# A change to a kernel

A Trainium2 kernel in raw Bass. Each change is traced through the code before it is run; then its result is given, and at the end why.

## The inputs

The reference program's inputs, by name, type and shape:

~~~text
L0_attn_hidden_states: float32 [16, 512, 256]
L0_attn_W_in: float32 [256, 1024]
L0_attn_conv_w: float32 [4, 512]
L0_attn_conv_b: float32 [512]
L0_attn_W_x: float32 [512, 48]
L0_attn_W_dt: float32 [16, 512]
L0_attn_b_dt: float32 [512]
L0_attn_A_log: float32 [512, 16]
L0_attn_D: float32 [512]
L0_attn_W_out: float32 [512, 256]
L0_ffn_w_gate: float32 [704, 256]
L0_ffn_w_up: float32 [704, 256]
L0_ffn_w_down: float32 [256, 704]
L1_attn_Wq: float32 [256, 256]
L1_attn_bq: float32 [256]
L1_attn_Wk: float32 [256, 256]
L1_attn_bk: float32 [256]
L1_attn_Wv: float32 [256, 256]
L1_attn_bv: float32 [256]
L1_attn_Wo: float32 [256, 256]
L1_attn_bo: float32 [256]
L1_ffn_base_w: float32 [256, 256]
L1_ffn_base_b: float32 [256]
L1_ffn_lora_A: float32 [256, 8]
L1_ffn_lora_B: float32 [8, 8, 256]
L1_ffn_router_w: float32 [8, 256]
L1_ffn_router_b: float32 [8]
~~~

## The kernel

This version passes the check below. Parts that the changes do not touch are left out, as marked.

~~~python
from contextlib import ExitStack
import numpy as np
import concourse.bass as bass
from concourse import mybir
F32 = mybir.dt.float32
BF16 = mybir.dt.bfloat16
I16 = mybir.dt.uint16
ALU = mybir.AluOpType
ACT = mybir.ActivationFunctionType
AX = mybir.AxisListType
P = 128
B, L, D = 16, 512, 256
T = L // P
KD = D // P
I = 704
IK = -(-I // P)
IL = I - (IK - 1) * P
QB = 16
DI = 512
C = DI // P
NS = 16
RK = 16
CONV = 4
H, HD = 16, 16
G = 4
J = H // G
E, R = 8, 8
EPS = 1e-5
MAGIC = 1.5 * 2.0 ** 22
BINADE = 2.0 ** 22 - 4.0
NUDGE = 1.0 + 2.0 ** -22
MASKED = -1e30
Q = 4
E8 = P // NS
ROUNDS = C * Q
PARTS = 2
WIDE = Q // PARTS
NU, ND, NX = 3, 2, 4
PIECES = ((0, 240), (240, 240), (480, 224))
PAIRS = ((0, 0), (0, 1), (0, 2), (1, 0), (1, 1), (2, 0))
POS = HD * len(PAIRS)
MAXROW = POS + 6
SROWS = MAXROW + 3
NPT = 8
SHARED = 2048 + NPT * 512 + 1024
FRONT = 1024 + 5 * I + IK * P
class Steps:
    def __init__(self, sem, names):
        self.sem, self.names, self.at = sem, names, 0
        self.index = {n: k + 1 for k, n in enumerate(names)}
        assert len(self.index) == len(names)
    def step(self, name):
        assert self.names[self.at] == name, (self.names[self.at], name)
        self.at = (self.at + 1) % len(self.names)
        return 1
    def after(self, run, name):
        return run * len(self.names) + self.index[name]
def after(start, steps):
    for t in steps:
        yield start + t
def weave(*threads):
    due = [next(t, None) for t in threads]
    while any(d is not None for d in due):
        k = min((d, k) for k, d in enumerate(due) if d is not None)[1]
        due[k] = next(threads[k], None)
def build(nc, a, out):
    with ExitStack() as ctx:
        def sb(name, shape, dt=F32):
            return ctx.enter_context(nc.sbuf_tensor(name, shape, dt))
        def pb(name):
            return ctx.enter_context(nc.psum_tensor(name, [P, 512], F32))
        def sem(name):
            return ctx.enter_context(nc.semaphore(name))
# ... lines 74 to 107 left out
        LAG = 2
        WORK = [(w, n) for step in range(B + LAG) for w, n in (("back", step - LAG), ("front", step), ("head", step)) if 0 <= n < B]
        FFNS = [e for e in WORK if e[0] != "head"]
        heads_before = lambda r: sum(w == "head" for w, _ in WORK[:WORK.index(FFNS[r])])
        class Norm:
            def __init__(self, tag, memory):
                self.stats = sb(f"stats_{tag}", [P, T, 6])
                self.mv = sb(f"mv_{tag}", [P, T, 2])
                self.var = sb(f"var_{tag}", [P, T])
                self.rstd = sb(f"rstd_{tag}", [P, T])
                self.hat = memory[:, 0:T * D].rearrange("p (t d) -> p t d", t=T)
                self.hat_t = memory[:, T * D:T * D + KD * L].rearrange("p (k l) -> p k l", k=KD)
                self.less, self.bias = sb(f"less_{tag}", [P, T]), sb(f"bias_{tag}", [P, T])
                self.dve = Steps(sem(f"norm_dve_{tag}"), [f"{s}{t}" for s in ("stats", "mv") for t in range(T)])
                self.pool = Steps(sem(f"norm_pool_{tag}"), ["less", "var", "rstd", "bias"])
                self.act = Steps(sem(f"norm_act_{tag}"), [f"hat{t}" for t in range(T)])
        nm, nr = Norm("m", sb("hats_m", [P, T * D + KD * L])), Norm("r", sb("hats_r", [P, T * D + KD * L]))
        QS = ["max", "scale", "nudged", "inverse", "scaled", "up", "down"]
        class Ffn:
            def __init__(self, tag, norm, memory, banks):
                def part(at, n):
                    return memory[:, at:at + n]
# ... lines 130 to 150 left out
            def bank(self, use):
                return self.banks[self.uses.index(use) % len(self.banks)]
        MB = [pb(f"m{n}") for n in range(2)]
        Y = pb("y")
        u = ctx.enter_context(nc.psum_tensor("u", [P, WIDE * L], F32))
        PG, PU, PD = [pb(n) for n in ("pg", "pu", "pd")]
        RB = [PG, PU, PD, Y]
        shared = sb("shared", [P, SHARED])
        front = sb("front", [P, FRONT])
        f = Ffn("m", nm, front, MB)
        def part(at, n):
            return shared[:, at:at + n]
        def fpart(at, n):
            return front[:, at:at + n].rearrange("p (b l) -> p b l", l=L)
# ... lines 165 to 176 left out
        gate = sb("gate", [P, 2, L])
        qh = part(0, 2 * G * L // 2).bitcast(BF16).rearrange("p (b g l) -> p b g l", b=2, g=G)
        kh = sb("kh", [P, 2, G, L], BF16)
        qk_parts = part(J * L + 2 * L, 3 * L).bitcast(BF16).rearrange("p (b w l) -> p b w l", b=2, w=3)
        va = sb("va", [P, T, H, HD + 1])
        mt = sb("mt", [P, T, G])
        mt_parts = sb("mt_parts", [P, T, 3, G], BF16)
        m_rows = sb("m_rows", [3 * G, L], BF16)
        pt = part(J * L, NPT * L).rearrange("p (n l) -> p n l", n=NPT)
        ot = part(J * L + NPT * L, L)
# ... lines 187 to 193 left out
        qk_scratch = nc.dram_tensor("qk_scratch", [4, 3, P, L], BF16, kind="Internal").ap()
        bc_scratch = nc.dram_tensor("bc_scratch", [B, 2 * NS, L], F32, kind="Internal").ap()
        dt_scratch = nc.dram_tensor("dt_scratch", [B, C, P, L], F32, kind="Internal").ap()
        dtx_scratch = nc.dram_tensor("dtx_scratch", [B, C, P, L], F32, kind="Internal").ap()
        xs_scratch = nc.dram_tensor("xs_scratch", [B, P, C, L], F32, kind="Internal").ap()
        gz_scratch = nc.dram_tensor("gz_scratch", [B, C, P, L], F32, kind="Internal").ap()
        loaded = sem("loaded")
        set_dve, set_act, set_pe, set_pool = sem("set_dve"), sem("set_act"), sem("set_pe"), sem("set_pool")
        x_loaded, stored = sem("x_loaded"), sem("stored")
        qk_saved, qk_loaded = [sem(f"qk_saved{u}") for u in range(2)], [sem(f"qk_loaded{b}") for b in range(2)]
        m_loaded = sem("m_loaded")
        bc_saved, bc_loaded = sem("bc_saved"), sem("bc_loaded")
        dt_saved, dtx_saved = [sem(f"dt_saved{b}") for b in range(2)], [sem(f"dtx_saved{b}") for b in range(2)]
# ... lines 207 to 209 left out
        PHASES = ["s0", "s1", "e0", "e1", "s2", "s3", "e2", "e3"]
        NG = T * len(PHASES) + 2
        def kind(k):
            if not 0 <= k < T * len(PHASES):
                return "", 0, 0
            return PHASES[k // T][0], int(PHASES[k // T][1]), k % T
        def units(w, t):
            n = min(G, L // ((t + 1) * P if w == "s" else L - t * P))
            return [(g, n) for g in range(0, G, n)]
        def scores_of(k):
            w, j, t = kind(k)
            return [f"{w}{j}{t}{g}" for g, _ in units(w, t)] if w else []
        def after_group(k):
            w2, j2, t2 = kind(k - 2)
            w1, j1, t1 = kind(k - 1)
            return ([f"ot{j2}"] if w2 == "e" and t2 == T - 1 else []) + ([f"p{j1}{t1}"] if w1 == "e" else []) + (
                [f"m{j1}"] if w1 == "s" and t1 == T - 1 else [])
        def act_after(k):
            w1, j1, t1 = kind(k - 1)
            return ([] if t1 < T - 1 else [f"m{j1}"] if w1 == "s" else [f"ot{j1}"] if w1 == "e" else [])
# ... lines 230 to 232 left out
        att_pe = Steps(sem("att_pe"), ["x0", "x1"] + [f"{w}{n}" for n in range(4) for w in ("qk", "rest", "last")] + [f"v{t}" for t in range(T)]
                       + [n for k in range(NG) for n in scores_of(k) + [f"{w}{g}" for w in after_group(k) for g in (range(G) if w[0] == "p" else [""])]]
                       + ["a0", "a1"] + [f"o{t}" for t in range(T)])
        att_act = Steps(sem("att_act"), ["x0", "x1"] + [n for n_ in range(4) for n in (f"one{n_}", f"two{n_}", f"three{n_}")]
                        + [n for k in range(NG) for n in (scores_of(k) if kind(k)[0] == "e" else []) + act_after(k)] + ["a0", "a1", "res0", "res1"])
        att_dve = Steps(sem("att_dve"), [f"v{t}" for t in range(T)]
# ... lines 239 to 248 left out
        scan_dve = Steps(sem("scan_dve"), [n for r in range(ROUNDS)
                                           for n in ([f"gate{r // Q - 1}"] if r >= Q and r % Q == 1 else []) + [f"{n}{r}{h}" for h in range(PARTS) for n in ("u", "scan")]]
                         + [f"gate{C - 1}"])
        scan_pool = Steps(sem("scan_pool"), [f"c{r}{h}" for r in range(ROUNDS) for h in range(PARTS)])
        CONVW = lambda tap, c: vec[:, tap * C + c:tap * C + c + 1]
        CONVB = lambda c: vec[:, 16 + c:17 + c]
        DSKIP = lambda c: vec[:, 20 + c:21 + c]
# ... lines 256 to 265 left out
        def blocks(ap):
            return ap.rearrange("p (n b) -> p n b", b=QB)
        def spread(ap, n):
            return ap.rearrange("p (n o) -> p n o", o=1).to_broadcast([P, n, QB])
        SET_QUANTISED = {"gate": 30, "up": 50, "down": 70}
        SET_DVE = 76
        n_loads = [0]
        SET_LOADS = 16 * (2 + 2 * len(PAIRS))
        block = ctx.enter_context(nc.Block())
        TILE_US = 10.5
        FFN_US = 41 + (T - 1) * TILE_US
        ATT_US = 107
        ATT_AT, LORA2_AT, BACK_US = 24, 24 + ATT_US, 48 + ATT_US
        ROUND_AT = lambda r: 13 + 11 * r
        HEAD_US, SCAN_US = 60, ROUND_AT(ROUNDS) + 26
        KEEP = {"a": 1, "back gu22": 5, "e230": 5, "lora0 x": 10, "s012": 3, "s122": 3, "s131": 3, "s230": 21, "sum1": 2, "sum10": 3,
                "sum11": 3, "sum12": 2, "sum2": 2, "sum3": 5, "sum6": 2, "sum7": 3, "sum9": 4}
        PERIOD = 298.94
        FRONT_PACE = (2.8, 5.6, 20.9, 31.3, 41.1, 54.7, 55.1, 57.3, 62.6, 82.7, 84.7, 87.1, 94.6, 98.1, 105.9, 112, 117.8, 118.3,
                      139.7, 148.3, 152.4, 170.9, 174.1, 186, 197.2, 207.7, 211.6, 215.4, 221.4, 223, 225.8, 234.2, 239.5, 253.7,
                      265.5, 270.3, 274.5, 283.4, 293.2, 293.9)
        SCAN_PACE = (273.6, 295.5, 309.3, 323.5, 333.5, 339.5, 340.3, 353, 361.4, 363.4, 383.7, 383.8, 395.6, 414.9, 417.5, 424.8,
                     430.4, 432.8, 444.3, 444.3, 451.2, 451.5, 466.3, 476.4, 482.2, 492.2, 504.2, 509.2, 513.7, 514, 541, 547.1,
                     558.8, 559.3, 567.4, 567.8, 569.2, 575, 612.5, 613.1)
        BACK_PACE = (705.5, 710.4, 713.1, 730.7, 732, 741.8, 744.9, 747.4, 754.9, 772.7, 783, 804.7, 817, 817.5, 817.9, 824,
                     835.9, 836.7, 837.5, 849, 856.4, 861, 866.6, 882.2, 888.9, 890.3, 892.8, 917.2, 918.6, 919.7, 921.4, 926.6,
                     953.6, 954.3, 955.8, 979.6, 1003.8, 1010.4, 1013.5, 1034.9)
        def GROUP_AT(k):
            return 24 + 2.2 * k
        att_events = [n for k in range(NG) for n in scores_of(k) + [w for w in after_group(k) if w[0] != "p"]]
        att_bank = {n: (PG, PU)[k % 2] for k, n in enumerate(att_events)}
        def heads(event, width, n):
            return att_bank[event][:, 0:n * width].rearrange("p (g l) -> p g l", g=n)
        def run(eng, ffn, head, scan, lora, attention):
            def first(step):
                for w, at in (("back", 0), ("front", FFN_US), ("head", 2 * FFN_US)):
                    n = step - LAG if w == "back" else step
                    if 0 <= n < B:
                        yield from after(at, head(n) if w == "head" else ffn(w == "front", FFNS.index((w, n)), WORK.index((w, n)), n))
            def second(i):
                yield from scan(i)
            def third(i):
                yield from lora(i, 2 * i, 3 * i)
                yield from after(ATT_AT, attention(i, 3 * i + 1))
                yield from after(LORA2_AT, lora(i, 2 * i + 1, 3 * i + 2))
            def paced(thread, length, pace, steps=B):
                grid = np.linspace(0, length, len(pace))
                for i in range(steps):
                    for t in thread(i):
                        yield PERIOD * i + np.interp(t, grid, pace)
            weave(paced(first, 2 * FFN_US + HEAD_US, FRONT_PACE, B + LAG), paced(second, SCAN_US, SCAN_PACE), paced(third, BACK_US, BACK_PACE))
        @block.sync
        def _(eng):
            def load(dst, src):
                n_loads[0] += 1
                eng.dma_start(dst, src).then_inc(loaded, 16)
# ... lines 322 to 354 left out
            def ffn(front, r, q, n):
                if front and n < B - 1:
                    yield FFN_US - 1
                    if n + 1 >= NX:
                        eng.wait_ge(stored, 16 * (n + 2 - NX))
                    eng.dma_start(xx[:, (n + 1) % NX, :, :], a["x"][n + 1].rearrange("(t p) d -> p t d", p=P)).then_inc(x_loaded, 16)
# ... lines 361 to 379 left out
                def load_gate(c):
                    n = C * i + c
                    if n >= 2:
                        eng.wait_ge(scan_dve.sem, scan_dve.after((n - 2) // C, f"gate{(n - 2) % C}"))
                    eng.wait_ge(gz_saved[c % 2], 16 * (2 * i + c // 2 + 1))
                    eng.dma_start(gate[:, n % 2, :], gz_scratch[i, c]).then_inc(gate_loaded[n % 2], 16)
                yield 0
                if i:
                    eng.wait_ge(scan_pool.sem, scan_pool.after(i - 1, f"c{ROUNDS - 1}{PARTS - 1}"))
                eng.wait_ge(bc_saved, 16 * (i + 1))
                for w in range(2):
                    eng.dma_start(bc[:, w, :], bc_scratch[i, w * NS:(w + 1) * NS].rearrange("s (o l) -> s o l", o=1).to_broadcast([NS, E8, L])
                                  ).then_inc(bc_loaded, 16)
                if i:
                    eng.wait_ge(scan_pe.sem, scan_pe.after(i - 1, f"o{T - 1}"))
                eng.wait_ge(xs_saved, 16 * (i + 1))
                eng.dma_start(skip[:, :, :], xs_scratch[i]).then_inc(skip_loaded, 16)
                for r in range(ROUNDS):
                    n, c = ROUNDS * i + r, r // Q
                    yield ROUND_AT(r) - 11
                    if n >= ND:
                        eng.wait_ge(scan_dve.sem, scan_dve.after((n - ND) // ROUNDS, f"scan{(n - ND) % ROUNDS}{PARTS - 1}"))
                    if r % Q == 0:
                        eng.wait_ge(dt_saved[c % 2], 64 * (2 * i + c // 2 + 1))
                        eng.wait_ge(dtx_saved[c % 2], 64 * (2 * i + c // 2 + 1))
                    def replicated(src):
                        rows = src[i, c].rearrange("(q e j) l -> q e (j l)", q=Q, j=Q)[r % Q]
                        return rows.rearrange("(o e) n -> o e n", o=1).to_broadcast([NS, E8, Q * L])
                    eng.dma_start(decay[:, n % ND, :], replicated(dt_scratch)).then_inc(decay_loaded[n % ND], 16)
                    yield ROUND_AT(r) - 10.9
                    if n >= NU:
                        eng.wait_ge(scan_pe.sem, scan_pe.after((n - NU) // ROUNDS, f"sum{(n - NU) % ROUNDS}"))
                    eng.dma_start(state[:, n % NU, :], replicated(dtx_scratch)).then_inc(state_loaded[n % NU], 16)
                    if r % Q == 2:
                        yield ROUND_AT(r) - 5
                        load_gate(c)
            def lora(i, r, q):
                if r % 2:
                    yield 23
                    eng.wait_ge(lora_act.sem, lora_act.after(r, "res1"))
                    eng.dma_start(out.rearrange("b (t p) d -> b p t d", p=P)[i], xx[:, i % NX, :, :]).then_inc(stored, 16)
            def attention(r, q):
                for n in range(4):
                    yield 13.2 + 2 * n
                    eng.wait_ge(att_act.sem, att_act.after(r, f"three{n}"))
                    eng.dma_start(qk_scratch[n].rearrange("w p l -> p w l"), qk_parts[:, n % 2, :, :]).then_inc(qk_saved[n // 2], 16)
                def load_set(j):
                    u, b, heads = j // 2, j % 2, slice(j * G, (j + 1) * G)
                    if j >= 2:
                        eng.wait_ge(att_pe.sem, att_pe.after(r, f"e{j - 2}{T - 1}0"))
                    else:
                        eng.wait_ge(qk_saved[u], 32 * (r + 1))
                    eng.dma_start(qh[POS:MAXROW, b, :, :].bitcast(I16), a["pos_q"][:, heads, :]).then_inc(qk_loaded[b], 16)
                    eng.dma_start(kh[POS:SROWS, b, :, :].bitcast(I16), a["pos_k"][:, heads, :]).then_inc(qk_loaded[b], 16)
                    if j >= 2:
                        eng.wait_ge(qk_saved[u], 32 * (r + 1))
                    for w, dst in enumerate((qh, kh)):
                        for n, pair in enumerate(PAIRS):
                            eng.dma_start(dst[n * HD:(n + 1) * HD, b, :, :],
                                          qk_scratch[2 * u + w, pair[w], b * G * HD:(b + 1) * G * HD, :].rearrange("(g c) l -> c g l", g=G)
                                          ).then_inc(qk_loaded[b], 16)
                def load_maxima(j):
                    eng.wait_ge(att_act.sem, att_act.after(r, f"m{j}"))
                    for w in range(3):
                        eng.dma_start(qh[MAXROW + w:MAXROW + w + 1, j % 2, :, :], m_rows[w * G:(w + 1) * G, :]).then_inc(m_loaded, 16)
                yield 20
                load_set(0)
                load_set(1)
                for k in range(NG):
                    w, j, t = kind(k - 1)
                    yield GROUP_AT(k) + 2.15
                    if w == "s" and t == T - 1:
                        load_maxima(j)
                    if w == "e" and t == T - 1 and j < 2:
                        load_set(j + 2)
            run(eng, ffn, head, scan, lora, attention)
            eng.wait_ge(stored, 16 * B)
        @block.gpsimd
        def _(eng):
            eng.memset(mhalf[:, :], -0.5)
            eng.memset(eps[:, :], EPS)
            eng.memset(ones[:, :], 1.0)
            eng.memset(one_row[:, :], 1.0)
            eng.memset(zero16[:, :], 0.0)
            eng.memset(gm[:, :, :], 1.0)
            eng.memset(w_x[:, :, RK:RK + 1], 0.0)
            eng.memset(va[:, :, :, :], 1.0).then_inc(set_pool, 1)
            def rstd(n, q):
                yield 3
                eng.wait_ge(n.dve.sem, n.dve.after(q, f"mv{T - 1}"))
                eng.tensor_scalar(n.less[:, :], n.mv[:, :, 0], -1.0, None, ALU.mult).then_inc(n.pool.sem, n.pool.step("less"))
                eng.tensor_tensor(n.var[:, :], n.mv[:, :, 1], eps[:, :], ALU.add).then_inc(n.pool.sem, n.pool.step("var"))
                eng.wait_ge(n.pool.sem, n.pool.after(q, "var"))
                eng.tensor_tensor(n.rstd[:, :], n.var[:, :], mhalf[:, :], ALU.pow).then_inc(n.pool.sem, n.pool.step("rstd"))
                eng.wait_ge(n.pool.sem, n.pool.after(q, "rstd"))
                eng.tensor_tensor(n.bias[:, :], n.less[:, :], n.rstd[:, :], ALU.mult).then_inc(n.pool.sem, n.pool.step("bias"))
            def ffn(front, r, q, n):
                yield from rstd(f.norm, q)
                for t in range(T):
                    yield 30.5 + TILE_US * t
                    eng.wait_ge(f.dve.sem, f.dve.after(r, f"down{t}"))
                    if t >= 2:
                        eng.wait_ge(f.pe.sem, f.pe.after(r, f"ht{t - 2}b"))
                    elif r:
                        eng.wait_ge(f.pe.sem, f.pe.after(r - 1, f"ht{T + t - 2}b"))
                    eng.tensor_tensor(blocks(f.hq[:, t % 2, :]), blocks(f.xn[:, 0:I]), spread(f.hsc[:, t % 2, :], I // QB), ALU.mult
                                      ).then_inc(f.pool.sem, f.pool.step(f"rescaled{t}"))
            def head(i):
                yield from rstd(nm, WORK.index(("head", i)))
            def scan(i):
                for r in range(ROUNDS):
                    n = ROUNDS * i + r
                    for h in range(PARTS):
                        yield ROUND_AT(r) + (9.0 * h + 9.0) / PARTS
                        st = state[:, n % NU, h * WIDE * L:(h + 1) * WIDE * L].rearrange("p (j l) -> p j l", j=WIDE)
                        if r == 0 and h == 0:
                            eng.wait_ge(bc_loaded, 32 * (i + 1))
                        m = r * PARTS + h + 1
                        eng.wait_ge(scan_dve.sem, scan_dve.after(i, f"u{m // PARTS}{m % PARTS}" if m < ROUNDS * PARTS else f"scan{r}{h}"))
                        eng.tensor_tensor(st, st, bc[:, 1:2, :].to_broadcast([P, WIDE, L]), ALU.mult
                                          ).then_inc(scan_pool.sem, scan_pool.step(f"c{r}{h}"))
            def lora(i, r, q):
                yield from rstd(nr, q)
            def attention(r, q):
                yield from rstd(nr, q)
            run(eng, ffn, head, scan, lora, attention)
        @block.scalar
        def _(eng):
            NL = 16 * n_loads[0]
# ... lines 509 to 545 left out
            def hats(n, q, x):
                yield 5
                eng.wait_ge(n.pool.sem, n.pool.after(q, "bias"))
                for t in range(T):
                    eng.activation(n.hat[:, t, :], x[:, t, :], ACT.Identity, bias=n.bias[:, t:t + 1], scale=n.rstd[:, t:t + 1]
                                   ).then_inc(n.act.sem, n.act.step(f"hat{t}"))
            def evac_hat(steps, run, pe, dst, banks):
                for k in range(KD):
                    eng.wait_ge(pe.sem, pe.after(run, f"x{k}"))
                    eng.activation(dst[:, k, :], banks[k][:, :], ACT.Copy).then_inc(steps.sem, steps.step(f"x{k}"))
            def ffn(front, r, q, n):
                x = xx[:, n % NX, :, :]
                if heads_before(r):
                    yield 4.9
                    for saved in dtx_saved:
                        eng.wait_ge(saved, 128 * heads_before(r))
                yield from hats(nm, q, x)
                yield 10.5
# ... lines 564 to 567 left out
                def tanh(t):
                    for p, (lo, width) in enumerate(PIECES):
                        yield 20.6 + p + TILE_US * t
                        eng.wait_ge(f.pe.sem, f.pe.after(r, f"gu{t}{p}"))
                        if t:
                            eng.wait_ge(f.dve.sem, f.dve.after(r, f"s{t - 1}{p}"))
                        elif r:
                            eng.wait_ge(f.dve.sem, f.dve.after(r - 1, f"s{T - 1}{p}"))
                        eng.activation(f.th[:, lo:lo + width], f.bank(f"gu{t}{p}")[:, 0:width], ACT.Tanh).then_inc(f.act.sem, f.act.step(f"th{t}{p}"))
# ... lines 577 to 656 left out
                            ins.then_inc(scan_act.sem, scan_act.step(f"decay{r}{j // WIDE}"))
                for b in range(2):
                    yield ROUND_AT(ROUNDS) + 9 + 5 * b
                    eng.wait_ge(scan_pe.sem, scan_pe.after(i, f"o{2 * b + 1}"))
                    eng.activation(xx[:, i % NX, 2 * b:2 * b + 2, :], Y[:, :].rearrange("p (t d) -> p t d", t=2), ACT.Copy
                                   ).then_inc(scan_act.sem, scan_act.step(f"res{b}"))
            def lora(i, r, q):
                yield from hats(nr, q, xx[:, i % NX, :, :])
                yield 9
                evac_hat(lora_act, r, lora_pe, nr.hat_t, (PU, PD))
                yield 12
                eng.wait_ge(lora_dve.sem, lora_dve.after(r, "less"))
                eng.activation(lx[:, :, :], lg[:, :, :], ACT.Exp).then_inc(lora_act.sem, lora_act.step("exp"))
                yield 16
                eng.wait_ge(lora_pe.sem, lora_pe.after(r, "gm"))
                eng.activation(gm_t, PU[0:E * R + 1, :], ACT.Copy).then_inc(lora_act.sem, lora_act.step("gm"))
                for b in range(2):
                    yield 19 + 2 * b
                    eng.wait_ge(lora_pe.sem, lora_pe.after(r, f"o{2 * b + 1}"))
                    eng.activation(xx[:, i % NX, 2 * b:2 * b + 2, :], (PD, PU)[b][:, :].rearrange("p (t d) -> p t d", t=2), ACT.Copy
                                   ).then_inc(lora_act.sem, lora_act.step(f"res{b}"))
            def attention(r, q):
                yield from hats(nr, q, xx[:, r % NX, :, :])
                yield 9
                evac_hat(att_act, r, att_pe, nr.hat_t, (PU, PD))
                for n in range(4):
                    for w, name in enumerate(("one", "two", "three")):
                        yield 11 + 2 * n + 0.8 * w
                        eng.wait_ge(att_pe.sem, att_pe.after(r, f"{('qk', 'rest', 'last')[w]}{n}"))
                        if w == 0:
                            if n >= 2:
                                eng.wait_ge(qk_saved[0], 32 * (r + 1))
                            elif r:
                                eng.wait_ge(qk_saved[1], 32 * r)
                        eng.activation(qk_parts[:, n % 2, w, :], (PG, PU)[n % 2][:, :], ACT.Identity, bias=bias_qk[:, n % 2, n // 2:n // 2 + 1]
                                       ).then_inc(att_act.sem, att_act.step(f"{name}{n}"))
                def save_maxima(j):
                    eng.wait_ge(att_pe.sem, att_pe.after(r, f"m{j}"))
                    if j or r:
                        eng.wait_ge(m_loaded, 48 * (J * r + j))
                    eng.activation(m_rows[:, :], att_bank[f"m{j}"][0:3 * G, :], ACT.Copy).then_inc(att_act.sem, att_act.step(f"m{j}"))
                def save_sums(j):
                    eng.wait_ge(att_pe.sem, att_pe.after(r, f"p{j}{T - 1}{G - 1}"))
                    if j:
                        eng.wait_ge(att_pe.sem, att_pe.after(r, f"ot{j - 1}"))
                    elif r:
                        eng.wait_ge(att_pe.sem, att_pe.after(r - 1, f"ot{J - 1}"))
                    eng.activation(ot, PD[:, :], ACT.Copy).then_inc(att_act.sem, att_act.step(f"ot{j}"))
                for k in range(NG):
                    w, j, t = kind(k)
                    for g, n in units(w, t) if w == "e" else ():
                        yield GROUP_AT(k) + 0.5 * g + 0.3
                        eng.wait_ge(att_pe.sem, att_pe.after(r, f"e{j}{t}{g}"))
                        jj, tt = divmod(j * T + t - NPT // G, T)
                        if jj >= 0:
                            eng.wait_ge(att_pe.sem, att_pe.after(r, f"p{jj}{tt}{g + n - 1}"))
                        elif r:
                            eng.wait_ge(att_pe.sem, att_pe.after(r - 1, f"p{J + jj}{tt}{g + n - 1}"))
                        slot, width = (t * G + g) % NPT, L - t * P
                        eng.activation(pt[:, slot:slot + n, 0:width], heads(f"e{j}{t}{g}", width, n), ACT.Exp
                                       ).then_inc(att_act.sem, att_act.step(f"e{j}{t}{g}"))
                    yield GROUP_AT(k) + 2.1
                    w, j, t = kind(k - 1)
                    if w == "s" and t == T - 1:
                        save_maxima(j)
                    if w == "e" and t == T - 1:
                        save_sums(j)
                for k in range(KD):
                    yield 99.5 + 0.5 * k
                    eng.wait_ge(att_pe.sem, att_pe.after(r, f"a{k}"))
                    eng.activation(nr.hat_t[:, k, :], (PG, PU)[k][:, :], ACT.Copy).then_inc(att_act.sem, att_act.step(f"a{k}"))
                for b in range(2):
                    yield 103 + 2 * b
                    eng.wait_ge(att_pe.sem, att_pe.after(r, f"o{2 * b + 1}"))
                    eng.activation(xx[:, r % NX, 2 * b:2 * b + 2, :], (PD, PG)[b][:, :].rearrange("p (t d) -> p t d", t=2), ACT.Copy
                                   ).then_inc(att_act.sem, att_act.step(f"res{b}"))
            run(eng, ffn, head, scan, lora, attention)
        @block.tensor
        def _(eng):
            n = 0
            def free(n):
                if n >= 4:
                    eng.wait_ge(set_act, 1 + n - 3)
            eng.wait_ge(loaded, 16 * n_loads[0])
            for w, which in enumerate(("gate", "up")):
                eng.wait_ge(set_dve, SET_QUANTISED[which])
                src = raw[which].rearrange("p (k d) -> p k d", k=IK)
                for k in range(KD):
                    for lo, hi in ((0, 4), (4, IK)):
# ... lines 746 to 776 left out
            def keep(site):
                bank = Y if mine["y"] else PD if mine["pd"] else None
                for _ in range(KEEP.get(site, 0) if bank is not None else 0):
                    eng.matmul(bank[:, :].rearrange("p (o l) -> p o l", o=L // P), zero16[:, :],
                               minus16[:, :].rearrange("p (o l) -> p o l", o=1).to_broadcast([P, L // P, P]),
                               start=False, stop=False, skip_group_check=True)
            def hat_transposes(n, steps, banks):
                for k in range(KD):
                    for t in range(T):
                        mm = eng.transpose(banks[k][:, t * P:(t + 1) * P], n.hat[:, t, k * P:(k + 1) * P], ident[:, :])
                    mm.then_inc(steps.sem, steps.step(f"x{k}"))
            def ffn(front, r, q, n):
# ... lines 789 to 793 left out
                def free(use):
                    before = f.uses.index(use) - len(f.banks)
                    if before >= 0:
                        user = f.uses[before]
                        if user[0] == "x":
                            eng.wait_ge(f.act.sem, f.act.after(r, user))
                        elif user[0] == "g":
                            eng.wait_ge(f.dve.sem, f.dve.after(r, f"h{user[2:]}"))
                        elif user[0] == "h":
                            eng.wait_ge(f.act.sem, f.act.after(r, f"{user}a"))
                        else:
                            eng.wait_ge(f.act.sem, f.act.after(r, f"res{user[2:]}"))
                def gate_up(t):
                    for p, (lo, width) in enumerate(PIECES):
                        yield 19 + p + TILE_US * t
                        if t == 0 and p == 0:
                            eng.wait_ge(f.act.sem, f.act.after(r, "x1"))
                        keep(f"{own} gu{t}{p}")
                        free(f"gu{t}{p}")
                        for k in range(KD):
                            mm = eng.matmul(f.bank(f"gu{t}{p}")[:, 0:2 * width], f.norm.hat_t[:, k, t * P:(t + 1) * P],
                                            w_gu[:, k, 2 * lo:2 * (lo + width)], start=(k == 0), stop=(k == KD - 1))
                        mm.then_inc(f.pe.sem, f.pe.step(f"gu{t}{p}"))
# ... lines 817 to 848 left out
                def project(m, bank):
                    for k in range(KD):
                        mm = eng.matmul(bank[:, :], w_in[:, k, m * P:(m + 1) * P], nm.hat_t[:, k, :], start=(k == 0), stop=(k == KD - 1))
                    mm.then_inc(head_pe.sem, head_pe.step(f"in{m}"))
# ... lines 853 to 945 left out
            def attention(r, q):
# ... lines 947 to 950 left out
                for n in range(4):
                    yield 10 + 2 * n
                    keep(f"qk{n}")
                    if n == 0:
                        eng.wait_ge(att_act.sem, att_act.after(r, "x1"))
                    if n >= 2:
                        eng.wait_ge(att_act.sem, att_act.after(r, f"three{n - 2}"))
                    u, weights = n // 2, (w_q, w_k)[n % 2]
                    for k in range(KD):
                        mm = eng.matmul((PG, PU)[n % 2][:, :], weights[:, k, u * P:(u + 1) * P], nr.hat_t[:, k, :],
                                        start=(k == 0), stop=(k == KD - 1))
                    mm.then_inc(att_pe.sem, att_pe.step(f"qk{n}"))
                    for w, name in enumerate(("rest", "last")):
                        yield 10.8 + 2 * n + 0.8 * w
                        keep(f"{name}{n}")
                        eng.wait_ge(att_act.sem, att_act.after(r, f"{('one', 'two')[w]}{n}"))
                        eng.matmul((PG, PU)[n % 2][:, :], minus16[:, :], qk_parts[:, n % 2, w, :], start=False, stop=True, skip_group_check=True
                                   ).then_inc(att_pe.sem, att_pe.step(f"{name}{n}"))
                for t in range(T):
                    yield 18 + t
                    keep(f"v{t}")
                    if t == 1:
                        eng.wait_ge(att_act.sem, att_act.after(r, "three2"))
                    if t >= 2:
                        eng.wait_ge(att_dve.sem, att_dve.after(r, f"v{t - 2}"))
                    for k in range(KD):
                        mm = eng.matmul((PD, PG)[t % 2][:, 0:D], nr.hat_t[:, k, t * P:(t + 1) * P], w_v[:, k, :],
                                        start=(k == 0), stop=(k == KD - 1))
                    mm.then_inc(att_pe.sem, att_pe.step(f"v{t}"))
                def free(event):
                    before = att_events.index(event) - 2
                    if before >= 0:
                        user = att_events[before]
                        if user[0] == "s":
                            eng.wait_ge(att_dve.sem, att_dve.after(r, user))
                        elif user[0] == "o":
                            eng.wait_ge(att_dve.sem, att_dve.after(r, f"att{user[2]}"))
                        else:
                            eng.wait_ge(att_act.sem, att_act.after(r, user))
                def scores(w, j, t, g, n):
                    event, b = f"{w}{j}{t}{g}", j % 2
                    width = (t + 1) * P if w == "s" else L - t * P
                    keep(event)
                    free(event)
                    if t == 0 and g == 0:
                        if w == "s":
                            eng.wait_ge(qk_loaded[b], SET_LOADS * (2 * r + j // 2 + 1))
                        else:
                            eng.wait_ge(m_loaded, 48 * (J * r + j + 1))
                    for h in range(n):
                        out = heads(event, width, n)[:, h, :]
                        if w == "s":
                            eng.matmul(out, qh[0:MAXROW, b, g + h, t * P:(t + 1) * P], kh[0:MAXROW, b, g + h, 0:width], start=(h == 0), stop=True, skip_group_check=True)
                        else:
                            eng.matmul(out, kh[0:SROWS, b, g + h, t * P:(t + 1) * P], qh[0:SROWS, b, g + h, t * P:L],
                                       start=(h == 0), stop=True, skip_group_check=True)
                    first, mask = (t * P, mask_q) if w == "s" else (0, mask_k)
                    eng.matmul(heads(event, width, n)[:, :, first:first + P], ident16[:, :],
                               mask[:, :].rearrange("p (o l) -> p o l", o=1).to_broadcast([P, n, P]), start=False, stop=True, skip_group_check=True
                               ).then_inc(att_pe.sem, att_pe.step(event))
                def maxima(j):
                    keep(f"m{j}")
                    eng.wait_ge(att_dve.sem, att_dve.after(r, f"md{j}"))
                    free(f"m{j}")
                    for t in range(T):
                        mm = eng.matmul(att_bank[f"m{j}"][0:3 * G, t * P:(t + 1) * P], mt_parts[:, t, :, :].rearrange("p w g -> p (w g)"),
                                        ident16[:, :], start=True, stop=True)
                    mm.then_inc(att_pe.sem, att_pe.step(f"m{j}"))
                def values(j, t):
                    keep(f"p{j}{t}")
                    mine["pd"] = False
                    for g in range(G):
                        n = units("e", t)[0][1]
                        eng.wait_ge(att_act.sem, att_act.after(r, f"e{j}{t}{g // n * n}"))
                        if t == 0 and g == 0 and j:
                            eng.wait_ge(att_act.sem, att_act.after(r, f"ot{j - 1}"))
                        eng.matmul(PD[32 * g:32 * g + HD + 1, t * P:L], va[:, t, j * G + g, :], pt[:, (t * G + g) % NPT, 0:L - t * P],
                                   start=(t == 0), stop=True, skip_group_check=True,
                                   tile_position=(0, 32 * g)).then_inc(att_pe.sem, att_pe.step(f"p{j}{t}{g}"))
                    mine["pd"] = t < T - 1
                def transpose_sums(j):
                    keep(f"ot{j}")
                    eng.wait_ge(att_act.sem, att_act.after(r, f"ot{j}"))
                    free(f"ot{j}")
                    for t in range(T):
                        mm = eng.transpose(att_bank[f"ot{j}"][:, t * P:(t + 1) * P], ot[:, t * P:(t + 1) * P], ident[:, :])
                    mm.then_inc(att_pe.sem, att_pe.step(f"ot{j}"))
                    mine["pd"] = True
                for k in range(NG):
                    for g, n in units(kind(k)[0], kind(k)[2]) if kind(k)[0] else ():
                        yield GROUP_AT(k) + 0.5 * g
                        if k == 0 and g == 0:
                            mine["pd"] = True
                            eng.wait_ge(att_dve.sem, att_dve.after(r, f"v{T - 1}"))
# ... lines 1045 to 1060 left out
                for t in range(T):
                    yield 101 + t
                    mine["pd"] = False
                    keep(f"o{t}")
                    eng.wait_ge(att_act.sem, att_act.after(r, "a1"))
                    cols = (PD, PG)[t // 2][:, t % 2 * D:(t % 2 + 1) * D]
                    for k in range(KD):
# ... lines 1068 to 1073 left out
        def _(eng):
# ... lines 1075 to 1121 left out
            def mark(name):
                at[0] += 1
                return set_dve, 1
            def wait(name=None):
                eng.wait_ge(set_dve, at[0])
# ... lines 1127 to 1153 left out
            def norm(n, q, x):
                yield 0
                for t in range(T):
                    eng.bn_stats(n.stats[:, t, :], x[:, t, :]).then_inc(n.dve.sem, n.dve.step(f"stats{t}"))
                eng.wait_ge(n.dve.sem, n.dve.after(q, f"stats{T - 1}"))
                eng.memset(pause[:, :], 0.0)
                for t in range(T):
                    eng.bn_aggr(n.mv[:, t, :], n.stats[:, t, :]).then_inc(n.dve.sem, n.dve.step(f"mv{t}"))
            def ffn(front, r, q, n):
                x = xx[:, n % NX, :, :]
                yield 0
                if front and n:
                    eng.wait_ge(x_loaded, 16 * n)
                if not front:
# ... lines 1168 to 1173 left out
                def free():
                    if r:
                        eng.wait_ge(f.pool.sem, f.pool.after(r - 1, f"rescaled{T - 1}"))
                    heads = heads_before(r)
                    if heads:
                        eng.wait_ge(xs_saved, 16 * heads)
                        for b in range(2):
                            eng.wait_ge(dt_saved[b], 128 * heads)
                            eng.wait_ge(gz_saved[b], 32 * heads)
# ... lines 1183 to 1186 left out
                def hidden(t):
# ... lines 1188 to 1198 left out
                    for _ in quantise_rows(f.hh[:, :], None, f.xn[:, 0:I], I, f.hsc[:, t % 2, :], (sm[0], sm[2], sm[3]),
                                           lambda s: (f.dve.sem, f.dve.step(f"{s}{t}")), lambda s: eng.wait_ge(f.dve.sem, f.dve.after(r, f"{s}{t}")),
                                           f.size[:, 0:I], lambda: eng.wait_ge(f.act.sem, f.act.after(r, f"size{t}")),
                                           free=lambda: t and eng.wait_ge(f.pool.sem, f.pool.after(r, f"rescaled{t - 1}"))):
                        yield 27.8 + TILE_US * t
                for t in range(T):
# ... lines 1205 to 1250 left out
            def scan(i):
                def finish(c):
                    n = C * i + c
                    eng.wait_ge(scan_pe.sem, scan_pe.after(i, f"sum{Q * c + Q - 1}"))
                    eng.wait_ge(gate_loaded[n % 2], 16 * (n // 2 + 1))
                    eng.tensor_tensor(skip[:, c, :], Y[:, :], gate[:, n % 2, :], ALU.mult).then_inc(scan_dve.sem, scan_dve.step(f"gate{c}"))
                for r in range(ROUNDS):
                    n = ROUNDS * i + r
                    if r >= Q and r % Q == 1:
                        yield ROUND_AT(r) - 1
                        finish(r // Q - 1)
# ... lines 1262 to 1280 left out
            def lora(i, r, q):
                x = xx[:, i % NX, :, :]
                yield 0
                if r % 2:
                    eng.wait_ge(att_act.sem, att_act.after(i, "res1"))
                else:
                    eng.wait_ge(f.act.sem, f.act.after(FFNS.index(("back", i)), f"res{T - 1}"))
# ... lines 1288 to 1297 left out
                def each(n):
                    return l1[:, n, :].rearrange("p (t o) -> p t o", o=1).to_broadcast([P, T, E])
# ... lines 1300 to 1312 left out
            def attention(r, q):
                yield 0
                eng.wait_ge(lora_act.sem, lora_act.after(2 * r, "res1"))
                yield from norm(nr, q, xx[:, r % NX, :, :])
                for t in range(T):
                    yield 19 + t
                    if t == 0 and r:
                        eng.wait_ge(att_pe.sem, att_pe.after(r - 1, f"p{J - 1}{T - 1}{G - 1}"))
                    eng.wait_ge(att_pe.sem, att_pe.after(r, f"v{t}"))
                    eng.tensor_tensor(va[:, t, :, 0:HD], (PD, PG)[t % 2][:, 0:D].rearrange("p (h r) -> p h r", r=HD),
                                      bv[:, :].rearrange("p (h r) -> p h r", r=HD), ALU.add).then_inc(att_dve.sem, att_dve.step(f"v{t}"))
                def split_maxima(j):
                    eng.wait_ge(att_dve.sem, att_dve.after(r, f"s{j}{T - 1}{G - 1}"))
                    if j:
                        eng.wait_ge(att_pe.sem, att_pe.after(r, f"m{j - 1}"))
                    elif r:
                        eng.wait_ge(att_pe.sem, att_pe.after(r - 1, f"m{J - 1}"))
                    eng.tensor_copy(mt_parts[:, :, 0, :], mt[:, :, :]).then_inc(att_dve.sem, att_dve.step(f"ma{j}"))
                    eng.wait_ge(att_dve.sem, att_dve.after(r, f"ma{j}"))
                    eng.tensor_tensor(mt[:, :, :], mt[:, :, :], mt_parts[:, :, 0, :], ALU.subtract).then_inc(att_dve.sem, att_dve.step(f"mb{j}"))
                    eng.wait_ge(att_dve.sem, att_dve.after(r, f"mb{j}"))
                    eng.tensor_copy(mt_parts[:, :, 1, :], mt[:, :, :]).then_inc(att_dve.sem, att_dve.step(f"mc{j}"))
                    eng.wait_ge(att_dve.sem, att_dve.after(r, f"mc{j}"))
                    eng.tensor_tensor(mt_parts[:, :, 2, :], mt[:, :, :], mt_parts[:, :, 1, :], ALU.subtract
                                      ).then_inc(att_dve.sem, att_dve.step(f"md{j}"))
                def divide(j):
                    o = att_bank[f"ot{j}"][:, :].rearrange("p (t g c) -> p t g c", t=T, g=G)
                    eng.wait_ge(att_pe.sem, att_pe.after(r, f"ot{j}"))
                    eng.reciprocal(rec[:, :, :], o[:, :, :, HD]).then_inc(att_dve.sem, att_dve.step(f"rec{j}"))
                    eng.wait_ge(att_dve.sem, att_dve.after(r, f"rec{j}"))
                    eng.tensor_tensor(nr.hat[:, :, j * G * HD:(j + 1) * G * HD].rearrange("p t (g c) -> p t g c", g=G), o[:, :, :, 0:HD],
                                      rec[:, :, :].rearrange("p t (g o) -> p t g o", o=1).to_broadcast([P, T, G, HD]), ALU.mult
                                      ).then_inc(att_dve.sem, att_dve.step(f"att{j}"))
                for k in range(NG):
                    w, j, t = kind(k)
                    if w == "s":
                        for g, n in units(w, t):
                            yield GROUP_AT(k) + 0.5 * g + 0.3
                            if t == 0 and g == 0 and j:
                                eng.wait_ge(att_dve.sem, att_dve.after(r, f"md{j - 1}"))
                            eng.wait_ge(att_pe.sem, att_pe.after(r, f"s{j}{t}{g}"))
                            eng.tensor_reduce(mt[:, t, g:g + n], heads(f"s{j}{t}{g}", (t + 1) * P, n), AX.X, ALU.max,
                                              negate=True).then_inc(att_dve.sem, att_dve.step(f"s{j}{t}{g}"))
                        if t == T - 1:
                            yield GROUP_AT(k) + 1.85
                            split_maxima(j)
                    for w in after_group(k):
                        if w[0] == "o":
                            yield GROUP_AT(k) + 1.9
                            divide(int(w[2]))
# ... lines 1363 to 1371 left out
    def rows(*each):
        full = np.stack([np.broadcast_to(e, (H, L)) for e in each]).astype(np.float32)
        return np.ascontiguousarray((full.view(np.uint32) >> 16).astype(np.uint16))
# ... lines 1375 to 1383 left out
_INS = {
# ... lines 1385 to 1391 left out
def kernel(**inputs):
# ... lines 1393 to 1398 left out
    for short, array in given.items():
        arrays[f"in_{short}_dram"] = array
        args[short] = nc.dram_tensor(f"in_{short}_dram", array.shape, mybir.dt.from_np(array.dtype), kind="ExternalInput").ap()
    out = nc.dram_tensor("out_0_dram", (B, L, D), F32, kind="ExternalOutput").ap()
# ... lines 1403 to 1406 left out
~~~

## The check

Each version is built for the chip and then run in the instruction-level simulator with its race detector on. The run must end, and the outputs must be finite and agree with the reference within bounds. A version can fail by a data race, a semaphore race, a deadlock, NaN or inf, wrong values, a read of memory that it has not written, or a refusal by the build. The simulator fills memory that was never written with NaN and refuses most reads of bytes that still belong to an earlier tile.

## Change 1, to the kernel above

~~~diff
--- before.py
+++ after.py
@@ -419,10 +419,6 @@
                     eng.wait_ge(lora_act.sem, lora_act.after(r, "res1"))
                     eng.dma_start(out.rearrange("b (t p) d -> b p t d", p=P)[i], xx[:, i % NX, :, :]).then_inc(stored, 16)
             def attention(r, q):
-                for n in range(4):
-                    yield 13.2 + 2 * n
-                    eng.wait_ge(att_act.sem, att_act.after(r, f"three{n}"))
-                    eng.dma_start(qk_scratch[n].rearrange("w p l -> p w l"), qk_parts[:, n % 2, :, :]).then_inc(qk_saved[n // 2], 16)
                 def load_set(j):
                     u, b, heads = j // 2, j % 2, slice(j * G, (j + 1) * G)
                     if j >= 2:
@@ -438,18 +434,12 @@
                             eng.dma_start(dst[n * HD:(n + 1) * HD, b, :, :],
                                           qk_scratch[2 * u + w, pair[w], b * G * HD:(b + 1) * G * HD, :].rearrange("(g c) l -> c g l", g=G)
                                           ).then_inc(qk_loaded[b], 16)
-                def load_maxima(j):
-                    eng.wait_ge(att_act.sem, att_act.after(r, f"m{j}"))
-                    for w in range(3):
-                        eng.dma_start(qh[MAXROW + w:MAXROW + w + 1, j % 2, :, :], m_rows[w * G:(w + 1) * G, :]).then_inc(m_loaded, 16)
                 yield 20
                 load_set(0)
                 load_set(1)
                 for k in range(NG):
                     w, j, t = kind(k - 1)
                     yield GROUP_AT(k) + 2.15
-                    if w == "s" and t == T - 1:
-                        load_maxima(j)
                     if w == "e" and t == T - 1 and j < 2:
                         load_set(j + 2)
             run(eng, ffn, head, scan, lora, attention)
@@ -690,11 +680,16 @@
                                 eng.wait_ge(qk_saved[1], 32 * r)
                         eng.activation(qk_parts[:, n % 2, w, :], (PG, PU)[n % 2][:, :], ACT.Identity, bias=bias_qk[:, n % 2, n // 2:n // 2 + 1]
                                        ).then_inc(att_act.sem, att_act.step(f"{name}{n}"))
+                    eng.wait_ge(att_act.sem, att_act.after(r, f"three{n}"))
+                    eng.dma_start(qk_scratch[n].rearrange("w p l -> p w l"), qk_parts[:, n % 2, :, :]).then_inc(qk_saved[n // 2], 16)
                 def save_maxima(j):
                     eng.wait_ge(att_pe.sem, att_pe.after(r, f"m{j}"))
                     if j or r:
                         eng.wait_ge(m_loaded, 48 * (J * r + j))
                     eng.activation(m_rows[:, :], att_bank[f"m{j}"][0:3 * G, :], ACT.Copy).then_inc(att_act.sem, att_act.step(f"m{j}"))
+                    eng.wait_ge(att_act.sem, att_act.after(r, f"m{j}"))
+                    for w in range(3):
+                        eng.dma_start(qh[MAXROW + w:MAXROW + w + 1, j % 2, :, :], m_rows[w * G:(w + 1) * G, :]).then_inc(m_loaded, 16)
                 def save_sums(j):
                     eng.wait_ge(att_pe.sem, att_pe.after(r, f"p{j}{T - 1}{G - 1}"))
                     if j:
~~~

### Trace

1. The hunks, in order.
   - Sync `attention`: the four `qk_scratch[n]` stores leave, with their `three{n}` waits. They touch `qk_parts`, `qk_scratch` and `qk_saved[n // 2]`.
   - Sync `load_maxima` and its call leave, with the `m{j}` wait. They touch `m_rows`, `qh[MAXROW..]` and `m_loaded`.
   - Scalar, end of each `n` trip: the same wait and the same store.
   - Scalar `save_maxima`: wait `m{j}`, then the same three DMAs.

2. Do the moved DMAs read finished data? For n=0, ACT issues `one0`, `two0`, `three0`, then `eng.wait_ge(att_act.sem, att_act.after(r, f"three{n}"))`, then the DMA. The wait is on a completion increment already issued ahead on the same queue, so it is met and orders the read after the write. `m{j}` has the same shape.

3. Can ACT block itself? At n=2, w=0 it waits `qk_saved[0] >= 32*(r+1)`. The two increments of 16 come from n=0 and n=1, whose DMAs ACT has already issued. At r=1, n=0 it waits `qk_saved[1] >= 32`, from n=2,3 of run 0. In `save_maxima(1)`, r=0, it waits `m_loaded >= 48`, from three DMAs issued in `save_maxima(0)`. At r=1, j=0 the value is 192 = 4 x 48, all issued. No cycle arises.

4. Can partial counts meet a wait? `qk_saved[0]` is read only at 32*(r+1), both DMAs complete. Run r+1 adds to it only after PE has passed run r's `s` phases, which need `qk_loaded`, which needs sync's `load_set` waits to have passed. For `m_loaded`, maxima 1 are issued only after the wait at 48, so the e0 wait at 48 cannot be filled by them. The last, j=3, r=15, gives 48*64 and is the PE wait value.

5. Is `qh[MAXROW..MAXROW+2, b]` free when ACT writes it? Set j=2 reuses b=0, last read by e0. ACT has waited `att_pe m2`, and `PHASES` puts e0 before s2. Matmuls complete in program order, so m2 implies the e0 reads ended. For run r+1, m0 follows e2 of run r. The e-phase reader of the new rows waits `m_loaded`. `load_set` writes rows 0 to MAXROW-1 of `qh`, disjoint from these.

6. Sync now reaches `load_set(0)` without the `three3` wait. It still waits `qk_saved[0] >= 32*(r+1)`, hence `three0` and `three1`, hence PE `qk0` of run r, which follows every PE read of the old `qh` and `kh`. Only `qk2`, `qk3` and the `v` projections lie in the gap, and none touches floats 0 to 2047 of `shared`. Before `load_set(2)`, the dropped `m1` wait is covered by `e030`, later in PE order.

7. Is `qk_scratch` safe between runs? Its write needs `three{n}` of run r+1, after the PE waits on `qk_loaded` at SET_LOADS*(2r+2). All of run r's reads have landed. The reads wait on `qk_saved[u]`.

8. Does `pt` overwrite `qk_parts` while n=2,3 are still being read? `qk_parts` occupies floats 3072 to 4607; `pt` slot 2 begins at 2048+1024=3072. Exp `e002` writes it, and no printed ACT wait for this run's increments of `qk_saved[1]` precedes it. Before the change, those DMAs preceded the set and maxima loads on sync. Now they precede the maxima loads on ACT, and `eng.wait_ge(m_loaded, 48 * (J * r + j + 1))` gates PE e0, which gates exp. The Trainium skill's DMA page states that, within one engine's queue, a completed later descriptor implies earlier ones finished reading; it also warns that a DMA may use only k of 16 engines, so this is not proof for every engine. The strength of the ordering is the same kind as before, on ACT's queue instead of sync's; what remains is that the maxima load is now the only carrier, since `qk_loaded` sits on another queue.

9. `m_rows` is rewritten only after `m_loaded >= 48*(J*r+j)`, so its readers are complete. `qk_parts[:, n % 2]` is rewritten at n=2 after `qk_saved[0]`, and at the next run after `qk_saved[1] >= 32*r`. Both stand.

10. Legality: plain bf16 copies with equal dtypes, issued from ACT, are HWDGE. A store has 128 x 3 rows, far below 65,535 descriptors. `Steps` order is untouched, because no step was added. Removed sync yields leave the rest ascending.

11. Partly left out: sync `head`, scalar `scan`, and the aliases of `shared`. Printed sync transfers carry their own waits.

12. The riskiest access is the read of `qk_parts` by stores n=2,3 against exp into `pt`; the line that carries it is the `m_loaded` wait in `scores`, behind the same ACT queue. A data race there is the remaining doubt. Every other moved access closes on a wait. The forecast is a pass.

Verdict before the run: it passes the check (chance of passing: 83 in 100).

### Result

The version failed with a data race.

~~~text
RaceCondition: Single-core race (core 0)
WRITE(shared) without proper synchronization with prior op READ(shared) that updates qk_saved1 to 16, but this WRITE only waited on qk_saved1 >= 0. The prior op is SDMA packets on HWDGE queue of Activation (qActDynamicHW) engines 0,1,2,3,4,5,6,7,8,9,10,11,12,13,14,15 (#2 on engine 0).
Prior Instruction I-6168 : ACT DMACopy wait:S[att_act]>=11 out=[dt.bfloat16@qk_scratch_set+393216:[[512, 128], [65536, 3], [1, 512]]] in=[dt.bfloat16@shared_set+6144:[[14336, 128], [512, 3], [1, 512]]] queue=qActDynamicHW mode=Copy oob_is_err=True cce_op=AluOpType.bypass single_packet=False ant_dge_precooked=True  update:S[qk_saved1]+=16
Current Instruction I-6246 : ACT Activation wait:S[att_pe]>=44 out=[dt.float32@shared_set+3072:[[7168, 128], [1, 512]]] in=[dt.float32@pu_set:[[512, 128], [1, 512]], 0, 1, 0] func=ActivationFunctionType.Exp  update:S[att_act]++1
~~~

## Trying a fix

Step 8 found it. I-6168 is store n=2 (393216 = 2 x 196608), read from float 3072; I-6246 is exp `e002` into `pt` slot 2. `m_loaded` covers only its own DMAs' engines, not the store's 16. ACT needs the full `qk_saved[1]` count before that exp.

~~~diff
--- before.py
+++ after.py
@@ -703,4 +703,6 @@
                         yield GROUP_AT(k) + 0.5 * g + 0.3
                         eng.wait_ge(att_pe.sem, att_pe.after(r, f"e{j}{t}{g}"))
+                        if j == 0 and t == 0 and g == 0:
+                            eng.wait_ge(qk_saved[1], 32 * (r + 1))
                         jj, tt = divmod(j * T + t - NPT // G, T)
                         if jj >= 0:
~~~

Stores n=2 and n=3 bring `qk_saved[1]` to exactly 32*(r+1), so both have finished reading `qk_parts` before the first exp; later exps follow on ACT. Both DMAs are issued earlier on ACT, so no cycle forms. The next increments come from the same ACT program after this wait, so the count is safe. What remains is a hidden second race through left-out aliases of `shared`, now that sync passes `load_set(0)` earlier. Chance of passing: 87 in 100.

The patched version failed with a data race.

~~~text
PsumBankConflict: PSUM bank conflict (core 0): PE WRITE(pu) and the earlier Activation READ(pu) both use PSUM bank 6, partitions 0-31, and nothing orders them: the earlier instruction is Activation instruction #4453 and engine PE is only synchronized with Activation instructions through #4452. Two engines may not access one 2048-byte PSUM bank within the same 32-partition quadrant at the same time, reads included and whether or not their bytes overlap (here partitions 0-127 on Activation and 0-127 on PE): the bank is one single-ported RAM per partition and the hardware does not arbitrate. On trn2 the NEFF runs to completion and NRT reports TRAINIUM_NC_ERROR_TYPE_PSUM_COLLISION (NRT_EXEC_COMPLETED_WITH_ERR, code 1004), a colliding read can return corrupted data and a colliding Activation or DVE write is mostly dropped; measured for every pairing of a PE write, an Activation read or write and a DVE read or write in one block, clean across quadrants and across banks. Order the two with a semaphore wait, or put them on different banks. (neuron-cc's scheduler fences such pairs, in a pass 
~~~

### A second try, on top of the first

The race on `shared` is gone, so the first cause and patch held; a second fault of the same change now shows. By the code, the Activation read of `pu` is likely `three3`, and #4452 is `two3`: PE waits `two3` before `last3`, then on nothing later from ACT. `att_events` puts `s000` on PG and `s010` on PU, where `free` skips the first two events. Sync's removed `three3` wait had stood before `load_set(0)`, so PE's `qk_loaded` wait carried it. Now `load_set(0)` needs only `qk_saved[0]`, thus `three0` and `three1`. PE must wait for `three3` before its first PU score. PG needs nothing, since `v1` waits `three2`. The entry of the score loop, beside the `att_dve` wait, supplies it directly in every run.

~~~diff
--- before.py
+++ after.py
@@ -1039,4 +1039,5 @@
                         if k == 0 and g == 0:
                             mine["pd"] = True
+                            eng.wait_ge(att_act.sem, att_act.after(r, "three3"))
                             eng.wait_ge(att_dve.sem, att_dve.after(r, f"v{T - 1}"))
                         scores(*kind(k), g, n)
~~~

`three3` completes only after its read of PU, so every later PE write to that bank follows it. It depends on `last3`, which PE issues earlier, so no cycle forms, and ACT's next `att_act` increment, `m0`, needs PE work after this wait. The other removed waits, on `m{j}`, are carried by the maxima loads or by `load_set`'s own waits. Left-out users of `shared` or a bank could still hold a third fault. Chance of passing: 88 in 100.

The patched version passed the check.

The run confirms the two waits together; neither was shown sufficient alone, and the patched version was not run on a chip. Both order a real conflict, so the patch cures and the stores stay on ACT. It orders slightly more than the conflicts need: `e000` and `e001` write `pt` slots 0 and 1, outside `qk_parts`, yet wait for both stores, and `s000` uses PG, yet waits for `three3`. Reading the PSUM message as `three3` rests on the code, since the message names no step.

## Why change 1 failed

Within one ring a later packet's write follows an earlier packet's read; across engines nothing is ordered. In the passing kernel the stores came before `load_set(0)` on SP's queue. Its pair loads have `HD` = 16 slowest rows on both sides, so k = 16 by the rule on the Trainium skill's DMA page, and PE waited for `qk_loaded`. All 16 engines were covered.

After the move, of the printed DMAs whose completion gates that exp, only the maxima loads follow on ACT's queue. Their source has 4 partitions, and their destination has one partition with `G` = 4 next, so k = 4. The message names the 16 engines of the store but not those of the maxima loads, so k = 4 is taken from the rule.

By that rule a chip is exposed too: engines 4 to 15 have no ordering. This was not run on a chip.

The second fault has its own rule: the skill's PSUM page forbids two engines in one bank and quadrant at once, so PE needs a wait that covers ACT's last read of PU. The `three3` wait on sync had given it indirectly.

The trace in hindsight. Step 8 found the right pair, then let it go: "The strength of the ordering is the same kind as before". It cited the limit of k engines without computing k. `m_rows[w * G:(w + 1) * G, :]` gives 4, while the displaced loads over `HD` rows give 16.

Step 6 is incomplete rather than false. It checked only floats of `shared` for the dropped `three3` wait and did not ask which bank PE writes next. The second run showed a conflict on PU, which by the printed code fits `s010` against the read of `three3`. Step 12 carries both faults on: it takes the `m_loaded` wait as what orders the stores before the exp, and its one remaining doubt leaves out the conflict on PU.

The semaphore totals in steps 3 and 4 and the `pt` offset hold.

To carry over. When a DMA moves from one HWDGE queue to another, compute k for the old and the new follower whose completion vouched for its reads, since a follower on 4 engines does not cover a 16-engine read. Trace each wait removed from the old queue through to the engines it protected indirectly, PSUM banks included.
